# A change to a kernel

A Trainium2 kernel in Tile for eight cores. Each change is traced through the code before it is run; then its result is given, and at the end why.

## The inputs

From the reference program:

~~~python
kernel_name = 'mk_flamingo_gated_d1_seqx_r4_3920bf'
~~~

The reference program's inputs, by name, type and shape, before any split over the cores:

~~~text
x: bfloat16 [8, 100, 512]
ctx_2048: bfloat16 [8, 361, 512]
g_xattn: bfloat16 [1]
g_ffn: bfloat16 [1]
L0_xattn_Wq: bfloat16 [512, 512]
L0_xattn_bq: bfloat16 [512]
L0_xattn_Wkv: bfloat16 [512, 1024]
L0_xattn_bkv: bfloat16 [1024]
L0_xattn_Wp: bfloat16 [512, 512]
L0_xattn_bp: bfloat16 [512]
L0_ffn_Wg: bfloat16 [16, 512]
L0_ffn_W1: bfloat16 [16, 352, 512]
L0_ffn_W3: bfloat16 [16, 352, 512]
L0_ffn_W2: bfloat16 [16, 512, 352]
L0_ffn_Ws1: bfloat16 [704, 512]
L0_ffn_Ws3: bfloat16 [704, 512]
L0_ffn_Ws2: bfloat16 [512, 704]
~~~

## The kernel

This version passes the check below. Parts that the changes do not touch are left out, as marked.

~~~python
import math
from contextlib import ExitStack
import numpy as np
import concourse.bass as bass
import concourse.tile as tile
from concourse import mybir
AF = mybir.ActivationFunctionType
ALU = mybir.AluOpType
AX = mybir.AxisListType
ET = mybir.EngineType
F32 = mybir.dt.float32
BF = mybir.dt.bfloat16
FH = mybir.dt.float16
I16 = mybir.dt.int16
ALLC = ("core_a", "core_b", "hbm")
GROUPS = [list(range(8))]
T = 100
TH = (64, 36)
NH = (512, 288)
M = 361
NK = 8 * M
NKP = 23 * 128
LN255 = math.log(255.0)
LHI = float(np.float16(LN255))
LLO = float(np.float16(LN255 - LHI))
MAGIC = 1536.0
def input_shard_spec():
    return {
        "x": (ALLC, None, None),
        "ctx_2048": (ALLC, None, None),
        "L0_ffn_W1": (ALLC, None, None),
        "L0_ffn_W3": (ALLC, None, None),
        "L0_ffn_W2": (ALLC, None, None),
        "L0_ffn_Ws1": (ALLC, None),
        "L0_ffn_Ws3": (ALLC, None),
        "L0_ffn_Ws2": (None, ALLC),
    }
class Runner:
    def __init__(self, gen, now):
        self.gen, self.ready, self.done = gen, now, False
    def run(self, now):
        while not self.done and self.ready <= now:
            try:
                self.ready = max(self.ready, now - 0.7) + next(self.gen)
            except StopIteration:
                self.done = True
    def finish(self):
        for _ in self.gen:
            pass
        self.done = True
def kernel(tc, ins, outs):
    nc = tc.nc
    ins = {k: (v if isinstance(v, bass.AP) else v[tuple(slice(None) for _ in v.shape)]) for k, v in ins.items()}
    out = outs[0][:, :, :]
    V, S, G, PE, SY = nc.vector, nc.scalar, nc.gpsimd, nc.tensor, nc.sync
# ... lines 56 to 61 left out
    with ExitStack() as es:
        P = es.enter_context(tc.sbuf_pool(name="persist", bufs=1))
        la_es = ExitStack()
        LA = la_es.enter_context(tc.sbuf_pool(name="loads", bufs=1))
# ... lines 66 to 68 left out
        cond = LA.tile([128, 3, 512], BF, name="cond")
        SY.dma_start(out=cond[:, 0:2, :], in_=cin[0:256, :].rearrange("(t p) c -> p t c", p=128))
        nc.scalar.dma_start(out=cond[0:105, 2, :], in_=cin[256:361, :])
        xs = P.tile([T, 512], BF, name="xs")
        nc.scalar.dma_start(out=xs[:], in_=xin)
        wkv_d = ins["L0_xattn_Wkv"].rearrange("(k p) n -> p k n", p=128)
        wk = LA.tile([128, 4, 512], BF, name="wk")
        wv = LA.tile([128, 4, 512], BF, name="wv")
        wq = LA.tile([128, 4, 512], BF, name="wq")
        SY.dma_start(out=wk[:], in_=wkv_d[:, :, 0:512])
        brow = P.tile([1, 2048], BF, name="brow")
        nc.scalar.dma_start(out=brow[:, 512:1536], in_=row(ins["L0_xattn_bkv"]))
        nc.scalar.dma_start(out=brow[:, 0:512], in_=row(ins["L0_xattn_bq"]))
        SY.dma_start(out=wq[:], in_=ins["L0_xattn_Wq"].rearrange("(k p) n -> p k n", p=128))
        SY.dma_start(out=wv[:], in_=wkv_d[:, :, 512:1024])
        SY.dma_start(out=brow[:, 1536:2048], in_=row(ins["L0_xattn_bp"]))
        gt = P.tile([128, 2], BF, name="gt")
        SY.dma_start(out=gt[:, 0:1], in_=row(ins["g_xattn"]).to_broadcast((128, 1)))
        SY.dma_start(out=gt[:, 1:2], in_=row(ins["g_ffn"]).to_broadcast((128, 1)))
        wg = LA.tile([16, 512], BF, name="wg")
        SY.dma_start(out=wg[:], in_=ins["L0_ffn_Wg"])
        xsb = P.tile([TH[1], 512], BF, name="xsb")
        SY.dma_start(out=xsb[:], in_=xin[TH[0]:T, :])
        wp = P.tile([64, 8, 512], BF, name="wp")
        SY.dma_start(out=wp[:], in_=ins["L0_xattn_Wp"].rearrange("(r p) n -> p r n", p=64))
        ws13n = LA.tile([88, 2, 512], BF, name="ws13n")
        SY.dma_start(out=ws13n[:, 0, :], in_=ins["L0_ffn_Ws1"])
        SY.dma_start(out=ws13n[:, 1, :], in_=ins["L0_ffn_Ws3"])
        ws2n = LA.tile([128, 4, 88], BF, name="ws2n")
        SY.dma_start(out=ws2n[:], in_=ins["L0_ffn_Ws2"].rearrange("(k p) i -> p k i", p=128))
        sel32 = LA.tile([16, 256], F32, name="sel32")
        idf = LA.tile([128, 128], F32, name="idf")
        idb = P.tile([128, 128], BF, name="idb")
        idh = P.tile([128, 128], FH, name="idh")
        wrm = LA.tile([128, 512], BF, name="wrm")
        ones1 = P.tile([1, 512], BF, name="ones1")
        onesk = P.tile([128, 32], FH, name="onesk")
        mag1 = P.tile([128, 1], FH, name="mag1")
        epsn = P.tile([128, 1], F32, name="epsn")
        KVn = LA.tile([128, 3, 8, 2, 64], FH, name="KVn")
        Qn = LA.tile([T, 8, 2, 64], FH, name="Qn")
        tg = P.tile([128, 2], F32, name="tg")
        selh = P.tile([16, 2, 128], FH, name="selh")
        KT = P.tile([128, 8, M], FH, name="KT")
        VT = P.tile([64, 8, M], FH, name="VT")
        vam = P.tile([64, 8], F32, name="vam")
        vam4 = P.tile([128, 4], F32, name="vam4")
        QTs = P.tile([128, 8, T], FH, name="QTs")
        RK = P.tile([128, NKP], FH, name="RK")
        RV = P.tile([64, NKP], FH, name="RV")
        rvm = P.tile([64, 8], F32, name="rvm")
        QT = P.tile([128, 8, T], FH, name="QT")
        QA = P.tile([128, 800], FH, name="QA")
        QB = P.tile([128, 64], FH, name="QB")
        Mn = [P.tile([128, 128], FH, name=f"Mn{i}") for i in range(2)]
        Ms = P.tile([64, 128], FH, name="Ms")
        W13T = P.tile([128, 2, 2, 4, 352], BF, name="W13T")
        W2T = P.tile([128, 2, 3, 512], BF, name="W2T")
        Ws13T = P.tile([128, 2, 4, 88], BF, name="Ws13T")
        Ws2T = P.tile([88, 512], BF, name="Ws2T")
        WgT = P.tile([128, 4, 16], BF, name="WgT")
        hT = [P.tile([128, 7, NH[h]], BF, name=f"hT{h}") for h in range(2)]
        cT = LA.tile([128, 4, M], BF, name="cT")
        Vn = P.tile([128, 23, 64], FH, name="Vn")
        sv = P.tile([64, 4], F32, name="sv")
        OT = [P.tile([64, NH[h]], FH, name=f"OT{h}") for h in range(2)]
        RO = [P.tile([64, 8, TH[h]], FH, name=f"RO{h}") for h in range(2)]
        x2 = [P.tile([TH[h], 512], F32, name=f"x2{h}") for h in range(2)]
        xTn = [P.tile([128, 4, TH[h]], FH, name=f"xTn{h}") for h in range(2)]
        XA = [P.tile([128, 8, 4, TH[h]], FH, name=f"XA{h}") for h in range(2)]
        wT = [P.tile([16, TH[h]], FH, name=f"wT{h}") for h in range(2)]
        WA = [P.tile([16, 8, TH[h]], FH, name=f"WA{h}") for h in range(2)]
        wB = [P.tile([128, 2, NH[h]], FH, name=f"wB{h}") for h in range(2)]
        NP = (1, 2)
        Y = [[P.tile([128, 8, 4 // NP[h], TH[h]], BF, name=f"Y{h}{p}") for p in range(NP[h])] for h in range(2)]
        A2 = [[P.tile([128, 8, 4 // NP[h], TH[h]], BF, name=f"A2{h}{p}") for p in range(NP[h])] for h in range(2)]
        x3 = [P.tile([TH[h], 512], BF, name=f"x3{h}") for h in range(2)]
        FN = [P.tile([TH[h], 8, 512], BF, name=f"FN{h}") for h in range(2)]
        def rstd(sp, mv, n):
            ve = sp.tile([128, 1], F32, tag="lnve", name="lnve")
            V.tensor_scalar(ve[0:n, :], mv, 1e-5, None, op0=ALU.add)
            rs = sp.tile([128, 1], F32, tag="lnrs", name="lnrs")
            G.tensor_tensor(rs[0:n, :], ve[0:n, :], epsn[0:n, :], op=ALU.pow)
            return rs
        with tc.sbuf_pool(name="wa", bufs=3) as wa, tc.psum_pool(name="pa", bufs=2) as pa, tc.psum_pool(name="pw", bufs=1) as pwm, \
                tc.manual_schedule(engines={ET.PE, ET.Activation, ET.DVE, ET.Pool}):
            warm = pwm.tile([128, 512], F32, name="warm")
            V.memset(wrm[:], 0.0)
            V.memset(epsn[:], -0.5)
            G.memset(idf[:], 0.0)
            G.affine_select(out=idf[:], in_=idf[:], compare_op=ALU.not_equal, fill=1.0, base=0, pattern=[[-1, 128]], channel_multiplier=1)
            V.memset(KVn[:].rearrange("p t s h d -> p (t s h) d")[:, :, 32:64], 1.0)
            V.tensor_copy(idb[:], idf[:])
            V.tensor_copy(idh[:], idf[:])
            V.memset(ones1[:], 1.0)
            V.memset(onesk[:], 1.0)
            V.memset(mag1[:], MAGIC)
            G.memset(Qn[:], 0.0)
            G.dma_start(out=sel32[:], in_=sel_dram[bass.ds(pid, 1), :].rearrange("o (p f) -> (o p) f", p=16))
            for i in range(9):
                PE.matmul(warm[:], wrm[:, 0:128], wrm[:], start=True, stop=True)
            for t in range(3):
                n = 128 if t < 2 else 105
                pt = pa.tile([128, 4, 128], BF, tag="trb", name="ptb")
                for k in range(4):
                    PE.transpose(pt[:, k, 0:n], cond[0:n, t, k * 128:(k + 1) * 128], idb[0:n, 0:n])
                S.copy(cT[:, :, t * 128:t * 128 + n], pt[:, :, 0:n])
            st = wa.tile([T, 6], F32, name="lnst")
            V.bn_stats(st[:], xs[:])
            mv = wa.tile([T, 2], F32, name="lnmv")
            V.bn_aggr(mv[:], st[:])
            rs = rstd(wa, mv[:, 1:2], T)
            xn = wa.tile([T, 512], FH, name="xn")
            V.tensor_scalar(xn[:], xs[:], mv[:, 0:1], rs[0:T, :], op0=ALU.subtract, op1=ALU.mult)
            G.memset(RK[:, NK:NKP], 0.0)
            G.memset(RV[:, NK:NKP], 0.0)
            G.memset(QB[:], 0.0)
            ks_ = [128, 128, 105]
            pk = []
            for t in range(3):
                n = ks_[t]
                p = pa.tile([128, 512], F32, tag="mm", name="pk", bufs=3)
                for k in range(4):
                    PE.matmul(p[0:n, :], cT[:, k, t * 128:t * 128 + n], wk[:, k, :], start=(k == 0), stop=False)
                PE.matmul(p[0:n, :], ones1[:, 0:n], brow[:, 512:1024], start=False, stop=True)
                pk.append(p)
                if t == 0:
                    xT = wa.tile([128, 4, T], FH, name="xT")
                    pt = pa.tile([128, 8, 128], FH, tag="trb", name="pt")
                    for k in range(4):
                        PE.transpose(pt[:, k, 0:T], xn[:, k * 128:(k + 1) * 128], idh[0:T, 0:T])
                    S.copy(xT[:], pt[:, 0:4, 0:T])
            pq = pwm.tile([T, 512], F32, name="pq")
            for k in range(4):
                PE.matmul(pq[:], xT[:, k, :], wq[:, k, :], start=(k == 0), stop=False)
            PE.matmul(pq[:], ones1[:, 0:T], brow[:, 0:512], start=False, stop=True)
            qf = wa.tile([T, 512], F32, name="qf")
            S.copy(qf[:], pq[:])
            qa = {}
            def q_red(i, src, n, scale, eng=None):
                am = wa.tile([128, 16], F32, tag="qam", name="qam", bufs=4)
                V.tensor_reduce(am[0:n, :], src.rearrange("p (h d) -> p h d", d=32), axis=AX.X, op=ALU.max, apply_absolute_value=True)
                sc = wa.tile([128, 16], F32, tag="qsc", name="qsc", bufs=4)
                V.tensor_scalar(sc[0:n, :], am[0:n, :], scale / 127.0, 1e-8, op0=ALU.mult, op1=ALU.max)
                qa[i] = [src, n, scale, sc]
            def q_inv(i):
                src, n, scale, sc = qa[i]
                iv = wa.tile([128, 16], F32, tag="qiv", name="qiv", bufs=4)
                V.reciprocal(iv[0:n, :], sc[0:n, :])
                if scale != 1.0:
                    V.tensor_scalar(iv[0:n, :], iv[0:n, :], scale, None, op0=ALU.mult)
                qa[i].append(iv)
            def q_round(i, E):
                src, n, scale, sc, iv = qa[i]
                ti = wa.tile([128, 512], I16, tag="qti", name="qti", bufs=4)
                E.tensor_tensor(ti[0:n, :].rearrange("p (h d) -> p h d", d=32), src.rearrange("p (h d) -> p h d", d=32),
                                iv[0:n, :].unsqueeze(2).to_broadcast((n, 16, 32)), op=ALU.mult)
                qa[i].append(ti)
            def q_scale(i, E, dst):
                src, n, scale, sc, iv, ti = qa[i]
                E.tensor_tensor(dst, ti[0:n, :].rearrange("p (h d) -> p h d", d=32), sc[0:n, :].unsqueeze(2).to_broadcast((n, 16, 32)), op=ALU.mult)
            kd = lambda t: KVn[0:ks_[t], t].rearrange("p s h d -> p (s h) d")[:, :, 0:32]
            def k_tr(t):
                n = ks_[t]
                ptk = pa.tile([128, 8, 128], FH, tag="trb", name="ptk")
                for s in range(8):
                    PE.transpose(ptk[:, s, 0:n], KVn[0:n, t, s].rearrange("p h d -> p (h d)"), idh[0:n, 0:n])
                S.copy(KT[:, :, t * 128:t * 128 + n], ptk[:, :, 0:n])
            def v_mm(j):
                pv = pa.tile([128, 512], F32, tag="mm", name="pv", bufs=3)
                for k in range(4):
                    PE.matmul(pv[:, 0:M], wv[:, k, j * 128:(j + 1) * 128], cT[:, k, :], start=(k == 0), stop=False)
                PE.matmul(pv[:, 0:M], brow[:, 1024 + 128 * j:1152 + 128 * j], ones1[:, 0:M], start=False, stop=True)
                return pv
            def v_out(j, pv):
                for hh in range(2):
                    S.copy(VT[:, 2 * j + hh, :], pv[64 * hh:64 * hh + 64, 0:M])
                V.tensor_reduce(vam4[:, j:j + 1], pv[:, 0:M], axis=AX.X, op=ALU.max, apply_absolute_value=True)
            RKv = RK[:, 0:NK].rearrange("p (r f) -> p r f", r=8)
            RVv = RV[:, 0:NK].rearrange("p (r f) -> p r f", r=8)
            with tc.collective(replica_groups=GROUPS, shared_outs=[RK[:], QT[:], RV[:], rvm[:]], sems=5) as cc:
                a2a = "R P S F -> S P R F"
                q_red(0, pk[0][0:128, :], 128, 1.0)
                q_inv(0)
                q_round(0, V)
                q_scale(0, V, kd(0))
                k_tr(0)
                q_red(1, pk[1][0:128, :], 128, 1.0)
                q_inv(1)
                q_round(1, V)
                q_red(3, qf[:], T, 1.0 / math.sqrt(32.0))
                q_inv(3)
                q_round(3, G)
                q_scale(1, V, kd(1))
                k_tr(1)
                cc.remote_dma_broadcast_einops(RKv[:, :, 0:256], KT[:, :, 0:256], remote_sem=cc.sems[1], rearrange=a2a)
                q_scale(3, G, Qn[:].rearrange("p s h d -> p (s h) d")[:, :, 0:32])
                q_red(2, pk[2][0:105, :], 105, 1.0)
                q_inv(2)
                q_round(2, V)
                q_scale(2, V, kd(2))
                k_tr(2)
                ptq = pa.tile([128, 8, 128], FH, tag="trb", name="ptq")
                for s in range(8):
                    PE.transpose(ptq[:, s, 0:T], Qn[:, s, :, :].rearrange("p h d -> p (h d)"), idh[0:T, 0:T])
                S.copy(QTs[:], ptq[:, :, 0:T])
                cc.remote_dma_broadcast_einops(RKv[:, :, 256:361], KT[:, :, 256:361], remote_sem=cc.sems[4], rearrange=a2a)
                cc.remote_dma_broadcast_einops(QT[:], QTs[:], remote_sem=cc.sems[0], rearrange=a2a)
                for j in range(4):
                    v_out(j, v_mm(j))
                for hh in range(2):
                    S.copy(vam[:].rearrange("p (j h) -> p h j", h=2)[:, hh, :], vam4[64 * hh:64 * hh + 64, :])
                cc.remote_dma_broadcast_einops(RVv, VT[:], remote_sem=cc.sems[2], rearrange=a2a)
                cc.remote_dma_broadcast_einops(rvm[:].unsqueeze(2), vam[:].unsqueeze(2), remote_sem=cc.sems[3], rearrange=a2a)
                cc.wait_inc(cc.sems[0], 16, acquire=[QT[:]])
                cc.wait_inc(cc.sems[1], 16, acquire=[RK[:]])
                cc.wait_inc(cc.sems[4], 16, acquire=[RK[:]])
                cc.wait_inc(cc.sems[2], 16, acquire=[RV[:]])
                cc.wait_inc(cc.sems[3], 16, acquire=[rvm[:]])
            S.activation(tg[:], gt[:], AF.Tanh)
            S.copy(selh[:], sel32[:].rearrange("p (e f) -> p e f", e=2))
            for wi in range(2):
                pw = pa.tile([128, 1024], BF, tag="trb", name="pws")
                for k in range(4):
                    PE.transpose(pw[:, k * 88:(k + 1) * 88], ws13n[:, wi, k * 128:(k + 1) * 128], idb[0:88, 0:88])
                S.copy(Ws13T[:, wi], pw[:, 0:352].rearrange("p (k i) -> p k i", k=4))
            pw = pa.tile([128, 1024], BF, tag="trb", name="pw2s")
            for k in range(4):
                PE.transpose(pw[0:88, k * 128:(k + 1) * 128], ws2n[:, k, :], idb[:])
            S.mul(Ws2T[:], pw[0:88, 0:512], 0.5)
            pw = pa.tile([128, 1024], BF, tag="trb", name="pwg")
            for k in range(4):
                PE.transpose(pw[:, k * 16:(k + 1) * 16], wg[:, k * 128:(k + 1) * 128], idb[0:16, 0:16])
            S.copy(WgT[:], pw[:, 0:64].rearrange("p (k i) -> p k i", k=4))
            for mt in Mn + [Ms]:
                G.memset(mt[:], 0.0)
                for h in range(2):
                    rows = slice(0, 128) if mt is not Ms else slice(32 * h, 32 * h + 32)
                    G.memset(mt[rows, 64 * h + 34:64 * h + 35], LHI)
                    G.memset(mt[rows, 64 * h + 35:64 * h + 36], LLO)
        la_es.close()
        tc.no_sync_barrier()
        for wi, nm in enumerate(("L0_ffn_W1", "L0_ffn_W3")):
            for e in range(2):
                SY.dma_start_transpose(out=W13T[:, wi, e], in_=ins[nm][e])
        for e in range(2):
            SY.dma_start_transpose(out=W2T[:, e, 0:2, :], in_=ins["L0_ffn_W2"][e][:, 0:256])
            SY.dma_start_transpose(out=W2T[:, e, 2:3, :], in_=ins["L0_ffn_W2"][e][:, 224:352])
        es.enter_context(tc.manual_schedule(engines={ET.PE, ET.Activation, ET.DVE, ET.Pool}))
        wb = es.enter_context(tc.sbuf_pool(name="wb", bufs=2))
        shared = RO + XA + WA + A2[0] + A2[1] + FN
        ccx = {}
        def c_gen(h, cc, alloc):
# ... lines 322 to 324 left out
            cc.remote_dma_broadcast_einops(RO[h][:], OT[h][:].rearrange("p (s f) -> p s f", s=8), remote_sem=sm[0], rearrange="R P S F -> S P R F")
            cc.wait_inc(sm[0], 16, acquire=[RO[h][:]])
            yield 3.0
            py = alloc([128, 512], F32)
# ... lines 329 to 334 left out
            st = wb.tile([128, 6], F32, tag="st6", name="st6")
            V.bn_stats(st[0:n, :], x2[h][:])
            yield 0.6
            mv = wb.tile([128, 2], F32, tag="mv2", name="mv2")
# ... lines 339 to 342 left out
            xn2 = wb.tile([128, 512], FH, tag="xn2", name="xn2")
# ... lines 344 to 349 left out
            cc.remote_dma_broadcast_einops(XA[h][:].rearrange("p r c t -> p r (c t)"), xTn[h][:].rearrange("p c t -> p (c t)"), remote_sem=sm[1], repeat="R p f -> S p R f")
            cc.wait_inc(sm[1], 16, acquire=[XA[h][:]])
            yield 1.0
            pl = alloc([128, 16], F32)[0:n, 0:16]
# ... lines 354 to 356 left out
            t16 = lambda nm: wb.tile([128, 16], F32, tag="g" + nm, name="g" + nm)[0:n, :]
            t1 = lambda nm: wb.tile([128, 1], F32, tag="g" + nm, name="g" + nm)[0:n, :]
            t8 = lambda nm: wb.tile([128, 8], F32, tag="g" + nm, name="g" + nm)[0:n, :]
# ... lines 360 to 372 left out
            gk = wb.tile([128, 4], F32, tag="ggk", name="ggk")[0:n, :]
# ... lines 374 to 385 left out
            wt = wb.tile([128, 16], FH, tag="gwt", name="gwt")[0:n, :]
            V.scalar_tensor_tensor(wt, mk, m8[:, 3:4], pn, op0=ALU.is_ge, op1=ALU.mult)
            yield 0.6
            pw = alloc([16, 128], FH)[0:16, 0:n]
            PE.transpose(pw, wt, idh[0:n, 0:n])
            S.copy(wT[h][:], pw)
            cc.remote_dma_broadcast_einops(WA[h][:], wT[h][:], remote_sem=sm[2], repeat="R p t -> S p R t")
            cc.wait_inc(sm[2], 16, acquire=[WA[h][:]])
            yield 2.5
            for e in range(2):
                pb = alloc([128, 512], F32)
                PE.matmul(pb[:, 0:NH[h]], selh[:, e, :], WA[h][:].rearrange("p r t -> p (r t)"), start=True, stop=True)
                S.copy(wB[h][:, e, :], pb[:, 0:NH[h]])
                yield 0.5
        def open_cc():
            return es.enter_context(tc.collective(replica_groups=GROUPS, shared_outs=[t[:] for t in shared], sems=11))
        chunks = [(c * 128, 128) for c in range(6)] + [(768, 32)]
        with tc.psum_pool(name="pst", bufs=2) as pst, tc.psum_pool(name="psm", bufs=3) as psm, tc.psum_pool(name="po", bufs=1) as po:
            mxs = {}
            es_t = {}
            VQ = wb.tile([64, NKP], FH, name="VQ", bufs=1)
            ors = {}
            def sm_pe(t):
                c, g = divmod(t, 6)
                q0, nq = chunks[c]
                nk = 512 if g < 5 else NK - 5 * 512
                ks = slice(g * 512, g * 512 + nk)
                if c < 6:
                    tl = []
                    for h in range(2):
                        ps = psm.tile([128, 512], F32, tag="sm", name="psm")
                        PE.matmul(ps[0:nq, 0:nk], QA[64 * h:64 * h + 64, q0:q0 + nq], RK[64 * h:64 * h + 64, ks],
                                  start=True, stop=True, tile_position=(64 * h, 0))
                        tl.append(ps)
                else:
                    ps = psm.tile([128, 512], F32, tag="sm", name="psm")
                    PE.matmul(ps[0:64, 0:nk], QB[:], RK[:, ks], start=True, stop=True)
                    tl = [ps]
                return tl, nk
            def sm_dve(t, tl, nk, tick):
                c, g = divmod(t, 6)
                if g == 0:
                    mxs[c] = wb.tile([128, 2, 6], F32, tag="mx", name="mx")
                mx = mxs[c]
                for h, ps in enumerate(tl):
                    n = 128 if c < 6 else 64
                    V.tensor_reduce(mx[0:n, h, g:g + 1], ps[0:n, 0:nk], axis=AX.X, op=ALU.max)
                    tick()
            def nm_dve(c):
                mx = mxs.pop(c)
                nm = wb.tile([128, 2], F32, tag="nm", name="nm")
# ... lines 437 to 450 left out
            def nm_pe(c):
                pm = psm.tile([128, 128], FH, tag="sm", name="pm")
                if c < 6:
                    PE.transpose(pm[:], Mn[c % 2][:], idh[:])
                else:
                    PE.transpose(pm[:, 0:64], Ms[:], idh[0:64, 0:64])
                return pm
            def nm_act(c, pm):
                q0, nq = chunks[c]
                for h in range(2):
                    o = 0 if c < 6 else 32 * h
                    S.copy(QA[64 * h + 32:64 * h + 64, q0:q0 + nq], pm[64 * h + 32:64 * h + 64, o:o + nq])
# ... lines 463 to 467 left out
            def st_pe(i):
                c, k0, nk = groups[i]
                q0, nq = chunks[c]
                ps = pst.tile([128, 2, 512], F32, tag="st", name="st")
                for j in range(nk):
                    kt = k0 + j
                    for h in range(2):
                        PE.matmul(ps[:, h, j * nq:(j + 1) * nq], RK[64 * h:64 * h + 64, kt * 128:(kt + 1) * 128],
                                  QA[64 * h:64 * h + 64, q0:q0 + nq], start=True, stop=True, tile_position=(64 * h, 0))
                return ps
            def ex(i, ps):
                c, k0, nk = groups[i]
                w = nk * chunks[c][1]
                e = wb.tile([128, 2, 512], FH, tag="e", name="e", bufs=6)
                S.activation(e[:, :, 0:w], ps[:, :, 0:w], AF.Exp)
                eq = wb.tile([128, 2, 512], FH, tag="eq", name="eq", bufs=6)
                G.tensor_scalar(eq[:, :, 0:w], e[:, :, 0:w], 1.0, MAGIC, op0=ALU.mult, op1=ALU.add)
                es_t[i] = (e, eq)
            def av_pe(i):
                c, k0, nk = groups[i]
                q0, nq = chunks[c]
                if k0 == 0:
                    ors[c] = po.tile([128, 128], F32, tag="o", name="o")
                o = ors[c]
                e, eq = es_t.pop(i)
                for j in range(nk):
                    kt = k0 + j
                    n = 128 if kt < 22 else 72
                    sl = slice(j * nq, (j + 1) * nq)
                    f = dict(start=(kt == 0), stop=(kt == 22))
                    for h in range(2):
                        PE.matmul(o[64 + 32 * h:96 + 32 * h, 0:nq], onesk[0:n, :], e[0:n, h, sl], tile_position=(0, 64 + 32 * h), **f)
                    for h in range(2):
                        PE.matmul(o[32 * h:32 * h + 32, 0:nq], Vn[0:n, kt, 32 * h:32 * h + 32], eq[0:n, h, sl], tile_position=(0, 32 * h), **f)
                return c if k0 + nk == 23 else None
            def norm(c):
                q0, nq = chunks[c]
                o = ors.pop(c)
                ls = wb.tile([64, 128], F32, tag="ls", name="ls")
                S.copy(ls[:, 0:nq], o[64:128, 0:nq])
                ot = wb.tile([64, 128], F32, tag="ot", name="ot")
                S.activation(ot[:, 0:nq], o[0:64, 0:nq], AF.Identity, scale=sv[:, 0:1], bias=sv[:, 2:3])
                nb = nq // 32
                tr = wb.tile([64, 128], F32, tag="tr", name="tr")
                V.transpose(tr[:, 0:nq], ls[:, 0:nq])
                r4 = wb.tile([64, 4], F32, tag="r4", name="r4")
                V.reciprocal(r4[:, 0:nb], tr[:, 0:nq].rearrange("p (b f) -> p b f", f=32)[:, :, 0])
                rb = wb.tile([64, 128], F32, tag="rb", name="rb")
                V.transpose(rb[:, 0:nq], r4[:, 0:nb].unsqueeze(2).to_broadcast((64, nb, 32)))
                h = 0 if c < 4 else 1
                G.tensor_tensor(OT[h][:, q0 - 512 * h:q0 - 512 * h + nq], ot[:, 0:nq], rb[:, 0:nq], op=ALU.mult)
            def vprep():
                va = wb.tile([64, 1], F32, name="va", bufs=1)
                V.tensor_reduce(va[:], rvm[:], axis=AX.X, op=ALU.max)
                V.tensor_scalar(sv[:, 0:1], va[:], 1.0 / 127.0, 1e-8, op0=ALU.mult, op1=ALU.max)
                vi = wb.tile([64, 1], F32, name="vi", bufs=1)
                V.reciprocal(vi[:], sv[:, 0:1])
                for g in range(3):
                    a, b = g * 1024, min(NKP, g * 1024 + 1024)
                    G.tensor_scalar(VQ[:, a:b], RV[:, a:b], vi[:], MAGIC, op0=ALU.mult, op1=ALU.add)
            def vpe(g):
                nt = 8 if g < 2 else 7
                pt = pst.tile([128, 8, 64], FH, tag="st", name="pvt")
                for j in range(nt):
                    kt = g * 8 + j
                    PE.transpose(pt[:, j, :], VQ[:, kt * 128:(kt + 1) * 128], idh[0:64, 0:64])
                S.activation(Vn[:, g * 8:g * 8 + nt, :], pt[:, 0:nt, :], AF.Copy, bias=-MAGIC)
            def vcol():
                pc = pst.tile([64, 512], F32, tag="st", name="pc")
                for kt in range(23):
                    n = 128 if kt < 22 else 72
                    PE.matmul(pc[:, 0:1], Vn[0:n, kt, :], mag1[0:n, :], start=(kt == 0), stop=(kt == 22))
                S.copy(sv[:, 1:2], pc[:, 0:1])
                V.scalar_tensor_tensor(sv[:, 2:3], sv[:, 1:2], -1.0, sv[:, 0:1], op0=ALU.mult, op1=ALU.mult)
            V.tensor_copy(QA[:, 0:512].rearrange("p (r t) -> p r t", r=8), QT[:, :, 0:64])
            S.copy(QA[:, 512:800].rearrange("p (r t) -> p r t", r=8), QT[:, :, 64:100])
            for h in range(2):
                S.copy(QB[64 * h:64 * h + 32, 32 * h:32 * h + 32], QA[64 * h:64 * h + 32, 768:800])
            LAG = 8
            NSM = 42
            STEP = 1.25
            ng = len(groups)
            pend_nm = None
            pend_norm = []
            avq = []
            ca = None
            def alloc_a(shape, dt):
                return psm.tile(shape, dt, tag="sm", name="ca")
            now = [0.0]
            def tick():
                now[0] += STEP / 2
                if ca is not None:
                    ca.run(now[0])
            t = 0
            while t < LAG + ng or avq:
                gi = t - LAG
                now[0] = t * STEP
                ps = st_pe(gi) if 0 <= gi < ng else None
                if t < NSM:
                    tl, nk = sm_pe(t)
                if t == 2:
                    vprep()
                if t in (4, 5, 6):
                    vpe(t - 4)
                if t == 7:
                    vcol()
                if pend_nm is not None:
                    pm = nm_pe(pend_nm)
                    nm_act(pend_nm, pm)
                    pend_nm = None
                for c in pend_norm:
                    norm(c)
# ... lines 580 to 595 left out
                if t < NSM:
                    sm_dve(t, tl, nk, tick)
                    if t % 6 == 5:
                        nm_dve(t // 6)
                        pend_nm = t // 6
                else:
                    tick()
                    tick()
                t += 1
            for c in pend_norm:
                norm(c)
            ca.finish()
        ph = es.enter_context(tc.psum_pool(name="ph", bufs=2))
        pyp = es.enter_context(tc.psum_pool(name="pyp", bufs=2))
        pmi = es.enter_context(tc.psum_pool(name="pmi", bufs=2))
        def alloc_b(shape, dt):
            return pmi.tile(shape, dt, tag="mi", name="mi")
        def st1(h, ic):
            N = NH[h]
            e, i3 = divmod(ic, 3)
            n = 88 if ic == 6 else 128
            o3 = (0, 128, 224)[i3]
            ps = []
            for wi in range(2):
                p = ph.tile([128, 512], F32, tag=f"h{wi}", name=f"h{wi}")
# ... lines 621 to 624 left out
            th = wb.tile([128, 512], FH, tag="th", name="th", bufs=3)
            S.activation(th[0:n, 0:N], ps[0][0:n, 0:N], AF.Tanh, scale=0.5)
            u = wb.tile([128, 512], F32, tag="u", name="u", bufs=3)
# ... lines 628 to 631 left out
            hh = wb.tile([128, 512], BF, tag="hh", name="hh", bufs=3)
            V.tensor_tensor(hh[0:n, 0:N], ps[1][0:n, 0:N], u[0:n, 0:N], op=ALU.mult)
            def mul():
                for r0, r1 in ([(0, 128)] if i3 < 2 else [(32, 64), (64, 128)]):
                    V.tensor_tensor(hT[h][r0:r1, ic, :], hh[r0:r1, 0:N], wB[h][r0:r1, e, :], op=ALU.mult)
            return mul
        order = [6, 0, 1, 2, 3, 4, 5]
        def st2_mm(h, p, c, ics):
            N = NH[h]
            for ic in ics:
                e, i3 = divmod(ic, 3)
                n = 88 if ic == 6 else 128
                w = Ws2T[:, c * 128:(c + 1) * 128] if ic == 6 else W2T[0:n, e, i3, c * 128:(c + 1) * 128]
                PE.matmul(p[:, 0:N], w, hT[h][0:n, ic, :], start=(ic == order[0]), stop=(ic == order[-1]))
        def st2_out(h, p, c):
            N = NH[h]
            per = 4 // NP[h]
            y = Y[h][c // per]
            S.copy(y[:, :, c % per, :], p[:, 0:N].rearrange("p (s t) -> p s t", s=8))
            if c % per == per - 1:
                sem = cc.sems[5 * h + 3 + (c // per) * 2] if h else cc.sems[3]
                a = A2[h][c // per]
                cc.remote_dma_broadcast_einops(a[:].rearrange("p r c t -> p r (c t)"), y[:].rearrange("p s c t -> p s (c t)"), remote_sem=sem, rearrange="R P S F -> S P R F")
                cc.wait_inc(sem, 16, acquire=[a[:]])
        def st2(h):
            pa_, pb_ = [pyp.tile([128, 512], F32, tag="y", name="y") for _ in range(2)]
            st2_mm(h, pa_, 0, order[:-1])
            st2_mm(h, pb_, 1, order[:-1])
            st2_mm(h, pa_, 0, order[-1:])
            st2_out(h, pa_, 0)
            st2_mm(h, pb_, 1, order[-1:])
            st2_out(h, pb_, 1)
            for c in (2, 3):
                p = pyp.tile([128, 512], F32, tag="y", name="y")
                st2_mm(h, p, c, order)
                st2_out(h, p, c)
        def tail_gen(h):
# ... lines 669 to 683 left out
            cc.remote_dma_broadcast_einops(FN[h][:], x3[h][:], remote_sem=sem, repeat="R p f -> S p R f")
            cc.wait_inc(sem, 16, acquire=[FN[h][:]])
            SY.dma_start(out=out[:, TH[0] * h:TH[0] * h + n, :].rearrange("b t c -> t b c"), in_=FN[h][:])
        for h in range(2):
# ... lines 688 to 713 left out
        for _ in tail_gen(1):
            pass
~~~

## The check

Each version is built for the chip and then run in the instruction-level simulator with its race detector on. The run must end, and the outputs must be finite and agree with the reference within bounds. A version can fail by a data race, a semaphore race, a deadlock, NaN or inf, wrong values, a read of memory that it has not written, or a refusal by the build. The simulator fills memory that was never written with NaN and refuses most reads of bytes that still belong to an earlier tile. Tile gives a tile its slot at its first write; tiles of one tag take their slots in the order in which the code first writes them, while other ready work may be reordered; a deadlock over slots is found when the kernel is built. The race detector takes semaphore waits and drains, with what follows from them, as order. Queue order serves between TensorE's matmuls and transposes, except in the row-tile case below; on another engine it does not order a compute instruction's write after an earlier compute instruction's read, whatever the distance. It also counts as data races, when nothing orders them, two engines on one PSUM bank and 32-partition quadrant, reads included; two matmuls from different row tiles of one tiling mode into one bank and quadrant; and two Pool instructions in which different Q7 cores both read or both write the same 16 partitions, the cores being counted from each operand's start partition. A wait on an engine's compute instruction covers its earlier compute instructions. Most reads of SBUF or PSUM bytes last written under another tensor's name are refused, padding included.

## Change 1, to the kernel above

~~~diff
--- before.py
+++ after.py
@@ -85,18 +85,18 @@
         gt = P.tile([128, 2], BF, name="gt")
         SY.dma_start(out=gt[:, 0:1], in_=row(ins["g_xattn"]).to_broadcast((128, 1)))
         SY.dma_start(out=gt[:, 1:2], in_=row(ins["g_ffn"]).to_broadcast((128, 1)))
-        wg = LA.tile([16, 512], BF, name="wg")
+        wg = P.tile([16, 512], BF, name="wg")
         SY.dma_start(out=wg[:], in_=ins["L0_ffn_Wg"])
         xsb = P.tile([TH[1], 512], BF, name="xsb")
         SY.dma_start(out=xsb[:], in_=xin[TH[0]:T, :])
         wp = P.tile([64, 8, 512], BF, name="wp")
         SY.dma_start(out=wp[:], in_=ins["L0_xattn_Wp"].rearrange("(r p) n -> p r n", p=64))
-        ws13n = LA.tile([88, 2, 512], BF, name="ws13n")
+        ws13n = P.tile([88, 2, 512], BF, name="ws13n")
         SY.dma_start(out=ws13n[:, 0, :], in_=ins["L0_ffn_Ws1"])
         SY.dma_start(out=ws13n[:, 1, :], in_=ins["L0_ffn_Ws3"])
-        ws2n = LA.tile([128, 4, 88], BF, name="ws2n")
+        ws2n = P.tile([128, 4, 88], BF, name="ws2n")
         SY.dma_start(out=ws2n[:], in_=ins["L0_ffn_Ws2"].rearrange("(k p) i -> p k i", p=128))
-        sel32 = LA.tile([16, 256], F32, name="sel32")
+        sel32 = P.tile([16, 256], F32, name="sel32")
         idf = LA.tile([128, 128], F32, name="idf")
         idb = P.tile([128, 128], BF, name="idb")
         idh = P.tile([128, 128], FH, name="idh")
@@ -150,9 +150,16 @@
             rs = sp.tile([128, 1], F32, tag="lnrs", name="lnrs")
             G.tensor_tensor(rs[0:n, :], ve[0:n, :], epsn[0:n, :], op=ALU.pow)
             return rs
-        with tc.sbuf_pool(name="wa", bufs=3) as wa, tc.psum_pool(name="pa", bufs=2) as pa, tc.psum_pool(name="pw", bufs=1) as pwm, \
-                tc.manual_schedule(engines={ET.PE, ET.Activation, ET.DVE, ET.Pool}):
-            warm = pwm.tile([128, 512], F32, name="warm")
+        ps_es = ExitStack()
+        pst = ps_es.enter_context(tc.psum_pool(name="pst", bufs=2))
+        psm = ps_es.enter_context(tc.psum_pool(name="psm", bufs=3))
+        po = ps_es.enter_context(tc.psum_pool(name="po", bufs=1))
+        smt = lambda shape, dt, nm: psm.tile(shape, dt, tag="sm", name=nm)
+        with tc.sbuf_pool(name="wa", bufs=3) as wa, tc.manual_schedule(engines={ET.PE, ET.Activation, ET.DVE, ET.Pool}):
+            warm = po.tile([128, 512], F32, tag="o", name="warm")
+            def dummy(k):
+                for _ in range(k):
+                    PE.matmul(warm[:], wrm[:, 0:128], wrm[:], start=True, stop=True)
             V.memset(wrm[:], 0.0)
             V.memset(epsn[:], -0.5)
             G.memset(idf[:], 0.0)
@@ -164,15 +171,18 @@
             V.memset(onesk[:], 1.0)
             V.memset(mag1[:], MAGIC)
             G.memset(Qn[:], 0.0)
+            G.memset(RK[:, NK:NKP], 0.0)
+            G.memset(RV[:, NK:NKP], 0.0)
+            G.memset(QB[:], 0.0)
             G.dma_start(out=sel32[:], in_=sel_dram[bass.ds(pid, 1), :].rearrange("o (p f) -> (o p) f", p=16))
-            for i in range(9):
-                PE.matmul(warm[:], wrm[:, 0:128], wrm[:], start=True, stop=True)
+            dummy(9)
             for t in range(3):
                 n = 128 if t < 2 else 105
-                pt = pa.tile([128, 4, 128], BF, tag="trb", name="ptb")
+                pt = smt([128, 4, 128], BF, "ptb")
                 for k in range(4):
                     PE.transpose(pt[:, k, 0:n], cond[0:n, t, k * 128:(k + 1) * 128], idb[0:n, 0:n])
                 S.copy(cT[:, :, t * 128:t * 128 + n], pt[:, :, 0:n])
+            dummy(5)
             st = wa.tile([T, 6], F32, name="lnst")
             V.bn_stats(st[:], xs[:])
             mv = wa.tile([T, 2], F32, name="lnmv")
@@ -180,104 +190,103 @@
             rs = rstd(wa, mv[:, 1:2], T)
             xn = wa.tile([T, 512], FH, name="xn")
             V.tensor_scalar(xn[:], xs[:], mv[:, 0:1], rs[0:T, :], op0=ALU.subtract, op1=ALU.mult)
-            G.memset(RK[:, NK:NKP], 0.0)
-            G.memset(RV[:, NK:NKP], 0.0)
-            G.memset(QB[:], 0.0)
             ks_ = [128, 128, 105]
-            pk = []
-            for t in range(3):
+            pka = pst.tile([128, 2, 512], F32, tag="st", name="pka")
+            pkb = pst.tile([128, 2, 512], F32, tag="st", name="pkb")
+            pk = [pka[:, 0, :], pkb[:, 0, :], pka[:, 1, :]]
+            pq = pkb[0:T, 1, :]
+            def k_mm(t):
                 n = ks_[t]
-                p = pa.tile([128, 512], F32, tag="mm", name="pk", bufs=3)
                 for k in range(4):
-                    PE.matmul(p[0:n, :], cT[:, k, t * 128:t * 128 + n], wk[:, k, :], start=(k == 0), stop=False)
-                PE.matmul(p[0:n, :], ones1[:, 0:n], brow[:, 512:1024], start=False, stop=True)
-                pk.append(p)
-                if t == 0:
-                    xT = wa.tile([128, 4, T], FH, name="xT")
-                    pt = pa.tile([128, 8, 128], FH, tag="trb", name="pt")
-                    for k in range(4):
-                        PE.transpose(pt[:, k, 0:T], xn[:, k * 128:(k + 1) * 128], idh[0:T, 0:T])
-                    S.copy(xT[:], pt[:, 0:4, 0:T])
-            pq = pwm.tile([T, 512], F32, name="pq")
+                    PE.matmul(pk[t][0:n, :], cT[:, k, t * 128:t * 128 + n], wk[:, k, :], start=(k == 0), stop=False)
+                PE.matmul(pk[t][0:n, :], ones1[:, 0:n], brow[:, 512:1024], start=False, stop=True)
+            k_mm(0)
+            xT = wa.tile([128, 4, T], FH, name="xT")
+            pt = smt([128, 8, 128], FH, "pt")
             for k in range(4):
-                PE.matmul(pq[:], xT[:, k, :], wq[:, k, :], start=(k == 0), stop=False)
-            PE.matmul(pq[:], ones1[:, 0:T], brow[:, 0:512], start=False, stop=True)
+                PE.transpose(pt[:, k, 0:T], xn[:, k * 128:(k + 1) * 128], idh[0:T, 0:T])
+            S.copy(xT[:], pt[:, 0:4, 0:T])
+            k_mm(1)
+            for k in range(4):
+                PE.matmul(pq, xT[:, k, :], wq[:, k, :], start=(k == 0), stop=False)
+            PE.matmul(pq, ones1[:, 0:T], brow[:, 0:512], start=False, stop=True)
             qf = wa.tile([T, 512], F32, name="qf")
-            S.copy(qf[:], pq[:])
+            S.copy(qf[:], pq)
+            k_mm(2)
             qa = {}
-            def q_red(i, src, n, scale, eng=None):
+            def q_red(i, src, n):
                 am = wa.tile([128, 16], F32, tag="qam", name="qam", bufs=4)
                 V.tensor_reduce(am[0:n, :], src.rearrange("p (h d) -> p h d", d=32), axis=AX.X, op=ALU.max, apply_absolute_value=True)
+                qa[i] = [src, n, am]
+            def q_sc(i, scale):
+                src, n, am = qa[i]
                 sc = wa.tile([128, 16], F32, tag="qsc", name="qsc", bufs=4)
                 V.tensor_scalar(sc[0:n, :], am[0:n, :], scale / 127.0, 1e-8, op0=ALU.mult, op1=ALU.max)
-                qa[i] = [src, n, scale, sc]
-            def q_inv(i):
-                src, n, scale, sc = qa[i]
                 iv = wa.tile([128, 16], F32, tag="qiv", name="qiv", bufs=4)
                 V.reciprocal(iv[0:n, :], sc[0:n, :])
                 if scale != 1.0:
                     V.tensor_scalar(iv[0:n, :], iv[0:n, :], scale, None, op0=ALU.mult)
-                qa[i].append(iv)
+                qa[i] = [src, n, sc, iv]
             def q_round(i, E):
-                src, n, scale, sc, iv = qa[i]
+                src, n, sc, iv = qa[i]
                 ti = wa.tile([128, 512], I16, tag="qti", name="qti", bufs=4)
                 E.tensor_tensor(ti[0:n, :].rearrange("p (h d) -> p h d", d=32), src.rearrange("p (h d) -> p h d", d=32),
                                 iv[0:n, :].unsqueeze(2).to_broadcast((n, 16, 32)), op=ALU.mult)
                 qa[i].append(ti)
             def q_scale(i, E, dst):
-                src, n, scale, sc, iv, ti = qa[i]
+                src, n, sc, iv, ti = qa[i]
                 E.tensor_tensor(dst, ti[0:n, :].rearrange("p (h d) -> p h d", d=32), sc[0:n, :].unsqueeze(2).to_broadcast((n, 16, 32)), op=ALU.mult)
             kd = lambda t: KVn[0:ks_[t], t].rearrange("p s h d -> p (s h) d")[:, :, 0:32]
             def k_tr(t):
                 n = ks_[t]
-                ptk = pa.tile([128, 8, 128], FH, tag="trb", name="ptk")
+                ptk = smt([128, 8, 128], FH, "ptk")
                 for s in range(8):
                     PE.transpose(ptk[:, s, 0:n], KVn[0:n, t, s].rearrange("p h d -> p (h d)"), idh[0:n, 0:n])
                 S.copy(KT[:, :, t * 128:t * 128 + n], ptk[:, :, 0:n])
-            def v_mm(j):
-                pv = pa.tile([128, 512], F32, tag="mm", name="pv", bufs=3)
+            def v_proj(j):
+                pv = smt([128, 512], F32, "pv")
                 for k in range(4):
                     PE.matmul(pv[:, 0:M], wv[:, k, j * 128:(j + 1) * 128], cT[:, k, :], start=(k == 0), stop=False)
                 PE.matmul(pv[:, 0:M], brow[:, 1024 + 128 * j:1152 + 128 * j], ones1[:, 0:M], start=False, stop=True)
-                return pv
-            def v_out(j, pv):
                 for hh in range(2):
                     S.copy(VT[:, 2 * j + hh, :], pv[64 * hh:64 * hh + 64, 0:M])
-                V.tensor_reduce(vam4[:, j:j + 1], pv[:, 0:M], axis=AX.X, op=ALU.max, apply_absolute_value=True)
             RKv = RK[:, 0:NK].rearrange("p (r f) -> p r f", r=8)
             RVv = RV[:, 0:NK].rearrange("p (r f) -> p r f", r=8)
             with tc.collective(replica_groups=GROUPS, shared_outs=[RK[:], QT[:], RV[:], rvm[:]], sems=5) as cc:
                 a2a = "R P S F -> S P R F"
-                q_red(0, pk[0][0:128, :], 128, 1.0)
-                q_inv(0)
+                q_red(0, pk[0], 128)
+                q_sc(0, 1.0)
                 q_round(0, V)
+                q_red(1, pk[1], 128)
                 q_scale(0, V, kd(0))
                 k_tr(0)
-                q_red(1, pk[1][0:128, :], 128, 1.0)
-                q_inv(1)
+                q_sc(1, 1.0)
+                q_red(3, pq, T)
                 q_round(1, V)
-                q_red(3, qf[:], T, 1.0 / math.sqrt(32.0))
-                q_inv(3)
+                q_sc(3, 1.0 / math.sqrt(32.0))
                 q_round(3, G)
                 q_scale(1, V, kd(1))
+                q_scale(3, G, Qn[:].rearrange("p s h d -> p (s h) d")[:, :, 0:32])
+                v_proj(0)
                 k_tr(1)
                 cc.remote_dma_broadcast_einops(RKv[:, :, 0:256], KT[:, :, 0:256], remote_sem=cc.sems[1], rearrange=a2a)
-                q_scale(3, G, Qn[:].rearrange("p s h d -> p (s h) d")[:, :, 0:32])
-                q_red(2, pk[2][0:105, :], 105, 1.0)
-                q_inv(2)
+                q_red(2, pk[2][0:105, :], 105)
+                q_sc(2, 1.0)
                 q_round(2, V)
                 q_scale(2, V, kd(2))
-                k_tr(2)
-                ptq = pa.tile([128, 8, 128], FH, tag="trb", name="ptq")
+                v_proj(1)
+                ptq = smt([128, 8, 128], FH, "ptq")
                 for s in range(8):
                     PE.transpose(ptq[:, s, 0:T], Qn[:, s, :, :].rearrange("p h d -> p (h d)"), idh[0:T, 0:T])
                 S.copy(QTs[:], ptq[:, :, 0:T])
+                cc.remote_dma_broadcast_einops(QT[:], QTs[:], remote_sem=cc.sems[0], rearrange=a2a)
+                k_tr(2)
                 cc.remote_dma_broadcast_einops(RKv[:, :, 256:361], KT[:, :, 256:361], remote_sem=cc.sems[4], rearrange=a2a)
-                cc.remote_dma_broadcast_einops(QT[:], QTs[:], remote_sem=cc.sems[0], rearrange=a2a)
-                for j in range(4):
-                    v_out(j, v_mm(j))
-                for hh in range(2):
-                    S.copy(vam[:].rearrange("p (j h) -> p h j", h=2)[:, hh, :], vam4[64 * hh:64 * hh + 64, :])
+                v_proj(2)
+                v_proj(3)
+                for g in range(8):
+                    V.tensor_reduce(vam[:, g:g + 1], VT[:, g, :], axis=AX.X, op=ALU.max, apply_absolute_value=True) if g % 2 else \
+                        V.tensor_reduce(vam[:, g:g + 1], VT[:, g, :], axis=AX.X, op=ALU.max, apply_absolute_value=True)
                 cc.remote_dma_broadcast_einops(RVv, VT[:], remote_sem=cc.sems[2], rearrange=a2a)
                 cc.remote_dma_broadcast_einops(rvm[:].unsqueeze(2), vam[:].unsqueeze(2), remote_sem=cc.sems[3], rearrange=a2a)
                 cc.wait_inc(cc.sems[0], 16, acquire=[QT[:]])
@@ -285,27 +294,31 @@
                 cc.wait_inc(cc.sems[4], 16, acquire=[RK[:]])
                 cc.wait_inc(cc.sems[2], 16, acquire=[RV[:]])
                 cc.wait_inc(cc.sems[3], 16, acquire=[rvm[:]])
-            S.activation(tg[:], gt[:], AF.Tanh)
-            S.copy(selh[:], sel32[:].rearrange("p (e f) -> p e f", e=2))
-            for wi in range(2):
-                pw = pa.tile([128, 1024], BF, tag="trb", name="pws")
-                for k in range(4):
-                    PE.transpose(pw[:, k * 88:(k + 1) * 88], ws13n[:, wi, k * 128:(k + 1) * 128], idb[0:88, 0:88])
-                S.copy(Ws13T[:, wi], pw[:, 0:352].rearrange("p (k i) -> p k i", k=4))
-            pw = pa.tile([128, 1024], BF, tag="trb", name="pw2s")
-            for k in range(4):
-                PE.transpose(pw[0:88, k * 128:(k + 1) * 128], ws2n[:, k, :], idb[:])
-            S.mul(Ws2T[:], pw[0:88, 0:512], 0.5)
-            pw = pa.tile([128, 1024], BF, tag="trb", name="pwg")
-            for k in range(4):
-                PE.transpose(pw[:, k * 16:(k + 1) * 16], wg[:, k * 128:(k + 1) * 128], idb[0:16, 0:16])
-            S.copy(WgT[:], pw[:, 0:64].rearrange("p (k i) -> p k i", k=4))
             for mt in Mn + [Ms]:
                 G.memset(mt[:], 0.0)
                 for h in range(2):
                     rows = slice(0, 128) if mt is not Ms else slice(32 * h, 32 * h + 32)
                     G.memset(mt[rows, 64 * h + 34:64 * h + 35], LHI)
                     G.memset(mt[rows, 64 * h + 35:64 * h + 36], LLO)
+        def small_weights(i):
+            if i == 0:
+                S.activation(tg[:], gt[:], AF.Tanh)
+                S.copy(selh[:], sel32[:].rearrange("p (e f) -> p e f", e=2))
+                return
+            pw = pst.tile([128, 1024], BF, tag="st", name="pws")
+            if i in (1, 2):
+                wi = i - 1
+                for k in range(4):
+                    PE.transpose(pw[:, k * 88:(k + 1) * 88], ws13n[:, wi, k * 128:(k + 1) * 128], idb[0:88, 0:88])
+                S.copy(Ws13T[:, wi], pw[:, 0:352].rearrange("p (k i) -> p k i", k=4))
+            else:
+                for k in range(4):
+                    PE.transpose(pw[0:88, k * 128:(k + 1) * 128], ws2n[:, k, :], idb[:])
+                S.mul(Ws2T[:], pw[0:88, 0:512], 0.5)
+                pw = pst.tile([128, 1024], BF, tag="st", name="pwg")
+                for k in range(4):
+                    PE.transpose(pw[:, k * 16:(k + 1) * 16], wg[:, k * 128:(k + 1) * 128], idb[0:16, 0:16])
+                S.copy(WgT[:], pw[:, 0:64].rearrange("p (k i) -> p k i", k=4))
         la_es.close()
         tc.no_sync_barrier()
         for wi, nm in enumerate(("L0_ffn_W1", "L0_ffn_W3")):
@@ -400,7 +413,7 @@
         def open_cc():
             return es.enter_context(tc.collective(replica_groups=GROUPS, shared_outs=[t[:] for t in shared], sems=11))
         chunks = [(c * 128, 128) for c in range(6)] + [(768, 32)]
-        with tc.psum_pool(name="pst", bufs=2) as pst, tc.psum_pool(name="psm", bufs=3) as psm, tc.psum_pool(name="po", bufs=1) as po:
+        if True:
             mxs = {}
             es_t = {}
             VQ = wb.tile([64, NKP], FH, name="VQ", bufs=1)
@@ -487,7 +500,7 @@
                 c, k0, nk = groups[i]
                 q0, nq = chunks[c]
                 if k0 == 0:
-                    ors[c] = po.tile([128, 128], F32, tag="o", name="o")
+                    ors[c] = po.tile([128, 512], F32, tag="o", name="o")
                 o = ors[c]
                 e, eq = es_t.pop(i)
                 for j in range(nk):
@@ -540,9 +553,6 @@
                 S.copy(sv[:, 1:2], pc[:, 0:1])
                 V.scalar_tensor_tensor(sv[:, 2:3], sv[:, 1:2], -1.0, sv[:, 0:1], op0=ALU.mult, op1=ALU.mult)
             V.tensor_copy(QA[:, 0:512].rearrange("p (r t) -> p r t", r=8), QT[:, :, 0:64])
-            S.copy(QA[:, 512:800].rearrange("p (r t) -> p r t", r=8), QT[:, :, 64:100])
-            for h in range(2):
-                S.copy(QB[64 * h:64 * h + 32, 32 * h:32 * h + 32], QA[64 * h:64 * h + 32, 768:800])
             LAG = 8
             NSM = 42
             STEP = 1.25
@@ -565,6 +575,12 @@
                 ps = st_pe(gi) if 0 <= gi < ng else None
                 if t < NSM:
                     tl, nk = sm_pe(t)
+                if t < 4:
+                    small_weights(t)
+                if t == 4:
+                    S.copy(QA[:, 512:800].rearrange("p (r t) -> p r t", r=8), QT[:, :, 64:100])
+                    for h in range(2):
+                        S.copy(QB[64 * h:64 * h + 32, 32 * h:32 * h + 32], QA[64 * h:64 * h + 32, 768:800])
                 if t == 2:
                     vprep()
                 if t in (4, 5, 6):
@@ -605,6 +621,7 @@
             for c in pend_norm:
                 norm(c)
             ca.finish()
+        ps_es.close()
         ph = es.enter_context(tc.psum_pool(name="ph", bufs=2))
         pyp = es.enter_context(tc.psum_pool(name="pyp", bufs=2))
         pmi = es.enter_context(tc.psum_pool(name="pmi", bufs=2))
~~~

### Trace

1. Hunks in order.
- `wg`, `ws13n`, `ws2n`, `sel32` move from pool `LA` to `P`.
- Pools `pa` and `pw` go. `pst` (2), `psm` (3) and `po` (1) open early in `ps_es`. `warm` becomes a tile of tag "o", and `dummy(k)` is new.
- The memsets of the `RK`/`RV` tails and of `QB` move earlier. `ptb` takes tag "sm". `dummy(5)` is added.
- `pk` becomes views of `pka`/`pkb` (tag "st"), and `pq` becomes `pkb[0:T, 1, :]`. `k_mm` is new and the K and Q matmuls are reordered.
- `q_red` is split into `q_red` and `q_sc`, and the `qa` lists change shape. `v_mm`/`v_out` become `v_proj`, and `vam` now comes from `VT`.
- The order within the collective changes: `q_red(3, pq, T)`, and QT is sent before the second RK part.
- `small_weights` moves the small transposes into the attention loop, using tag "st".
- `o` widens to 512 columns. The `QA[:, 512:800]` and `QB` copies move to t == 4. `ps_es.close()` replaces the with-exit.

2. SBUF. The moved tiles add to `P`, per partition, 512*2 + 2*512*2 + 4*88*2 + 256*4 = 1024 + 2048 + 704 + 1024 = 4800 bytes, and leave `LA` smaller by the same. The first phase holds `P` plus `LA` together, so its sum is unchanged. In the second phase the printed `P` tiles come to roughly 130 KB (FN 16384, W13T 11264, hT 11200, wp 8192 and so on), and the large `wb` tags (e 12288, eq 12288, VQ 5888, u 6144) add several tens of KB. Some `wb` tiles are left out, but the growth is small and the printed part is well below the roughly 208 KiB that are usable. Nothing fails here.

3. PSUM capacity. `pst` tiles are [128, 2, 512] F32, 4096 bytes or two banks; two buffers take 4. `psm` takes 3 and `po` takes 1. The total is 8 of 8 banks. The later pools `ph` (tags h0 and h1, 2 each, so 4), `pyp` 2 and `pmi` 2 also make 8, and they open after `ps_es.close()`. The widened `o` is 2048 bytes, one bank, matching `warm`. Space closes.

4. Do two accumulation groups meet in a bank? `pka[:, 0, :]` holds K tile 0 and `pka[:, 1, :]` K tile 2. `pkb[:, 0, :]` holds K tile 1 and `pkb[:, 1, :]` pq. Each row is 512*4 = 2048 bytes, one bank, so each group has its own and no `start` clears another's bits.

5. Slots of tag "sm", in first-write order: ptb0, ptb1, ptb2, pt, ptk0, pv0, ptk1, pv1, ptq, ptk2, pv2, pv3, then the loop's psm. Could a slot wait on later work? ptk0 (the fifth) needs ptb1's slot, freed by `S.copy(cT...)`. pv0 needs ptb2's, freed likewise. ptk1 needs `pt`'s, freed by `S.copy(xT...)`. pv1 needs ptk0's, freed by the KT copy. Every release precedes its need in program order on PE and Activation, so no cycle forms.

6. Slots of tag "st": pka, pkb, then pws at t=1, pws at t=2, pws and pwg at t=3, pvt at t=4, 5, 6, pc at t=7, and `st_pe` from t=8. pws needs the slot of pka or pkb, whose last readers, `q_round(2, V)` and `q_round(3, G)`, are both earlier in the code. Each later tile is read by an Activation instruction issued after its transposes or matmuls. At t=3 `pw` is copied to `Ws2T` before pwg is written, and there are two slots. This closes.

7. Who writes what the moved readers use? `small_weights` runs after `la_es.close()`, but reads `gt`, `sel32`, `ws13n`, `ws2n`, `wg` and `idb`, all now in `P`. `wrm` and `cT` stay in `LA`, and their readers (`dummy`, `k_mm`, `v_proj`) run before the close. At t=4 the copy writes QA columns 512:800. The first `sm_pe` that needs them is c=4, t=24, and QB is first used at c=6, t=36. `nm_act` for c=4 comes at t=30, after the copy. QB's memset is now early and the copies follow it. Nothing is read unwritten.

8. `vam`: `V.tensor_reduce(vam[:, g:g + 1], VT[:, g, :], ...)` for g=0, 3, 7 reads 64 partitions of FP16 in `VT`, written by `S.copy(VT[:, 2 * j + hh, :], ...)` with 2j+hh covering 0..7. Both arms of the conditional are the same instruction. The maximum is now of rounded FP16 values, a difference of at most half an FP16 step, too small to matter. `vam4` has no reader left.

9. The quantiser by hand, i=0: `q_red(0, pk[0], 128)` stores [src, 128, am]. `q_sc(0, 1.0)` replaces it with [src, n, sc, iv]. `q_round(0, V)` unpacks four and appends ti. `q_scale` unpacks five. The counts agree. For i=0, 1, 2 `src` is PSUM and the engine passed to `q_round` is V, which reads one PSUM tensor plus iv from SBUF; that is legal.

10. i=3: `q_red(3, pq, T)` stores src = `pq`, where `pq = pkb[0:T, 1, :]` and `pkb` is `pst.tile(...)`, a PSUM tile. `q_sc(3, 1.0 / math.sqrt(32.0))` writes `qa[i] = [src, n, sc, iv]` with src unchanged. Then comes `q_round(3, G)`. Does anything swap in `qf` between? `qf` is written by `S.copy(qf[:], pq)`, but no later printed line names it; the old call was `q_red(3, qf[:], T, ...)`. So `E.tensor_tensor(ti..., src.rearrange("p (h d) -> p h d", d=32), iv..., op=ALU.mult)` runs with E = `nc.gpsimd` and its first input in PSUM bank 1 of `pkb`. The PSUM page of the Trainium skill states that GpSimd has no PSUM port and that any GpSimd operation with a PSUM operand fails the verifier ("GPSIMD Instructions cannot access PSUM"). The engine is named explicitly, so no automatic choice redirects it. The instruction is traced unconditionally on every build.

11. Remaining places. `q_scale(3, G, ...)` reads ti and sc from SBUF, legal. `S.copy(qf[:], pq)` and V's `tensor_reduce` of pq touch one bank from two engines; both are reads in one tile, a pair that dependency tracking by bank serialises. The reordered sends keep their semaphores: RK on 1 and 4, QT on 0, RV on 2, rvm on 3, each met by its own `wait_inc`. The parts left out of `c_gen`, `nm_dve`, `st1` and `tail_gen` are not printed and carry no weight here.

12. Weighing. Space, slots, moved reads and semaphores close on printed lines. The Pool `tensor_tensor` on `pq` is certain on every schedule and is met at build time, before any simulated race or value could count. The forecast is that the build refuses the kernel over a GpSimd operand in PSUM.

Verdict before the run: the build refuses it (chance of passing: 3 in 100).

### Result

The version was refused by the build.

~~~text
ValueError: I-337 (InstTensorTensor): ins[0], tensor 'pkb_269', is in PSUM, which the Pool engine (nc.gpsimd) cannot read or write, and the compiler refuses it. Issue this instruction on nc.vector or nc.scalar, or give it a tensor in SBUF
~~~

## Trying a fix

Step 10 found it: I-337, the refused InstTensorTensor, is `q_round(3, G)`, and its ins[0], 'pkb_269', is `pq`, a view of `pkb`. Passing `qf[:]` to `q_red(3, ...)` gives Pool the SBUF copy already made; the other rounds run on Vector.

~~~diff
--- before.py
+++ after.py
@@ -262,5 +262,5 @@
                 k_tr(0)
                 q_sc(1, 1.0)
-                q_red(3, pq, T)
+                q_red(3, qf[:], T)
                 q_round(1, V)
                 q_sc(3, 1.0 / math.sqrt(32.0))
~~~

Both Pool steps of index 3 then read only SBUF. `S.copy(qf[:], pq)` stands before the collective and fills all T rows, so the new wait on Activation closes no cycle and takes no extra space. Banks remain at 8, and the slots of tags "sm" and "st" are unchanged. What remains is a race or a space fault that the early refusal hid, perhaps around the left-out loop lines; the printed lines show none. Chance of passing: 85 in 100.

The patched version was refused by the build.

~~~text
(TensorTensor: I-337)Source Kernel "test_kernel:timed_kernel"File "kernel.py",line 233 [ERROR] [NCC_EBIR028] Integer TensorTensor operation mult requires matching dtypes for all operands, got in0=float32 in1=float32 out=int16 - All operands of an integer TensorTensor operation on Pool must have the same dtype. Shift operations are the exception where in1 (shift amount) must be uint32.
~~~

### A second try, on top of the first

The first fault is gone: I-337 now has float32 for in0, from `qf`, and no PSUM refusal. The patch fell short, since the engine was wrong for this instruction as well. The new message names the same I-337: on Pool an integer `TensorTensor` needs one dtype for in0, in1 and out. `q_round(3, G)` multiplies `qf` (float32) by `iv` (float32) into `ti`, which is int16, as `I16` says. Vector runs the same product for indices 0, 1 and 2. `q_scale(3, G, ...)` mixes too: `ti` int16, `sc` float32, `Qn` float16; its output is not an integer, and the message leaves open whether the same rule meets it. Both calls therefore go to Vector. A float32 `ti` on Pool would lose the rounding to integers. The other printed Pool `tensor_tensor` calls, in `rstd` and `norm`, have only float operands.

~~~diff
--- before.py
+++ after.py
@@ -265,7 +265,7 @@
                 q_round(1, V)
                 q_sc(3, 1.0 / math.sqrt(32.0))
-                q_round(3, G)
+                q_round(3, V)
                 q_scale(1, V, kd(1))
-                q_scale(3, G, Qn[:].rearrange("p s h d -> p (s h) d")[:, :, 0:32])
+                q_scale(3, V, Qn[:].rearrange("p s h d -> p (s h) d")[:, :, 0:32])
                 v_proj(0)
                 k_tr(1)
~~~

Neither integer product is left on Pool, and Vector already accepts both forms for K. `Qn` is still zeroed on Pool first, and that cross-engine write order is tracked. The four `qti` buffers cover the four indices, no tile is added, and Vector waits only on `qf`, copied before the collective, so no cycle forms. A further fault in the left-out parts, or a race not yet reached, remains possible. Chance of passing: 82 in 100.

The patched version passed the check.

The pass, not run on a chip, confirms that the patch cures the build's refusals. It gives up the Pool work on index 3 and the direct reduction of `pq`. With the round on Vector, `pq` could likely stay its source. Moving `q_scale` was not tested alone. The starting kernel holds the same two Pool products and passes; the runs do not explain that difference.

## Why change 1 failed

The rule that decides the first refusal comes from the message, and the Trainium skill's page on the Partial Sum Buffer states it too: GpSimd has no PSUM access. `q_round(3, G)` also stands in the passing kernel. What protected it there was `q_red(3, qf[:], T, ...)`, whose source is an SBUF tile.

The second refusal, met once `qf[:]` was back, rests on another rule, which its message gives: except for shifts, an integer `TensorTensor` on Pool needs one dtype for both inputs and the output. The product into the `I16` tile `ti` breaks it wherever its float inputs lie.

The change did not bring that mix in. The starting kernel issues the same product on Pool, with the same dtypes, and is given as passing. So no printed line shows what protected it from this rule before the change, and the runs show only that the build refused it after the first try and accepted it on Vector.

On a chip. The build refuses this version, so no program exists and nothing reaches a chip.

The trace in hindsight. The forecast of a refusal over a Pool operand in PSUM was right, and step 10 decided it. The trace stopped at that operand's memory. Step 11 calls `q_scale(3, G, ...)` legal because it reads SBUF; it weighs no dtypes, and no run tried that call alone under the rule of the second message.

The refusals settle only the Pool product. The patched version's pass covers the eight-bank budget, the tag orders and the moved `small_weights` of steps 3 to 7, since it keeps those parts of the change. It also covers step 8: `vam` still comes from the FP16 `VT`, and the outputs stay within the check's bounds. Step 2's total stays a partial sum, because some `wb` tiles are left out, but the build found room.

To carry over. When a change replaces an SBUF copy with the PSUM view it came from, follow that operand through every helper that stores it and check the engine of each later reader; a Pool instruction may not take it. Then compare the dtypes of that instruction's inputs and output as well, since one refusal can hide another on the same instruction.
